# A change to a kernel

A Trainium2 kernel in raw Bass. Each change is traced through the code before it is run; then its result is given, and at the end why.

## The inputs

From the reference program:

~~~python
kernel_name = 'mk_sandwich_d1_jaxref_r4_55cc02'
~~~

The reference program's inputs, by name, type and shape:

~~~text
L0_attn_query: float32 [2, 2048, 256]
L0_attn_key_param: float32 [1, 32, 256]
L0_attn_Wq: float32 [256, 256]
L0_attn_bq: float32 [256]
L0_attn_Wk: float32 [256, 256]
L0_attn_bk: float32 [256]
L0_attn_Wv: float32 [256, 256]
L0_attn_bv: float32 [256]
L0_attn_Wo: float32 [256, 256]
L0_attn_bo: float32 [256]
L0_ffn_slot_query: float32 [1, 16, 256]
L0_ffn_d_Wq: float32 [256, 256]
L0_ffn_d_Wk: float32 [256, 256]
L0_ffn_d_Wv: float32 [256, 256]
L0_ffn_d_Wo: float32 [256, 256]
L0_ffn_d_bq: float32 [256]
L0_ffn_d_bk: float32 [256]
L0_ffn_d_bv: float32 [256]
L0_ffn_d_bo: float32 [256]
L0_ffn_c_Wq: float32 [256, 256]
L0_ffn_c_Wk: float32 [256, 256]
L0_ffn_c_Wv: float32 [256, 256]
L0_ffn_c_Wo: float32 [256, 256]
L0_ffn_c_bq: float32 [256]
L0_ffn_c_bk: float32 [256]
L0_ffn_c_bv: float32 [256]
L0_ffn_c_bo: float32 [256]
L0_ffn_e_ln_g: float32 [16, 256]
L0_ffn_e_ln_b: float32 [16, 256]
L0_ffn_e_W1: float32 [16, 256, 1024]
L0_ffn_e_b1: float32 [16, 1024]
L0_ffn_e_Wg: float32 [16, 256, 1024]
L0_ffn_e_bg: float32 [16, 1024]
L0_ffn_e_W2: float32 [16, 1024, 256]
L0_ffn_e_b2: float32 [16, 256]
~~~

## The kernel

This version passes the check below. Parts that the changes do not touch are left out, as marked.

~~~python
from contextlib import ExitStack
import concourse.bass as bass
from concourse import mybir
ALU = mybir.AluOpType
ACT = mybir.ActivationFunctionType
F32 = mybir.dt.float32
BF16 = mybir.dt.bfloat16
I32 = mybir.dt.int32
AX_X = mybir.AxisListType.X
P = 128
D = 256
C = D // P
NB, L = 2, 2048
NH, DH = 16, 16
NS = 32
NE, FF = 16, 1024
J = FF // P
TG = 4
GT = TG * P
NG = NB * L // GT
GB = L // GT
KT = L // P
HR = TG * NH
TOP = 8
EPS = 1e-5
FIXES = NS - TOP
EB = 3
CO = 4
SCALE = DH ** -0.5
def build(nc, A, out):
    with ExitStack() as ctx:
        def sb(name, shape, dt=F32):
            return ctx.enter_context(nc.sbuf_tensor(name, shape, dt))
        def sem(name):
            return ctx.enter_context(nc.semaphore(name))
        bank = [ctx.enter_context(nc.psum_tensor(f"bank{i}", [P, 512], F32)) for i in range(8)]
# ... lines 37 to 43 left out
        heads = sb("heads", [P, 2048])
# ... lines 45 to 50 left out
        R = len(slots_of)
        loads = ([(0, 0), (0, 1)] + [l for e in range(1, NE) for l in ((e, 0), (e, 1), (e - 1, 2))] + [(NE - 1, 2)])
        turn_of = {l: n for n, l in enumerate(loads)}
        scr = tuple(a.rearrange("p (h j s) -> p h j s", h=NH, j=KT) for a in (arena[:, 4096:12288], scr1[:, :]))
# ... lines 55 to 61 left out
        def fold(at, n, parts=P):
# ... lines 63 to 88 left out
        bcol = miscT[:, 128:146].rearrange("p (v m) -> p v m", m=2)
        ABQ, ABK, ABV, DBQ, DBK, DBV, CBQ, CBK, CBV = range(9)
        lift = sb("lift", [P, 3, 2])
# ... lines 92 to 98 stand in the diff
        mv = sb("mv", [P, 3, TG, 2])
        veps = sb("veps", [P, 3, TG])
        rstd = sb("rstd", [P, 3, TG])
# ... lines 102 to 106 left out
        above = sb("above", [P, TG * 512], BF16)
        top = sb("top", [P, HR, TOP])
        tau = sb("tau", [P, HR])
        cnt = sb("cnt", [P, HR])
# ... lines 111 to 113 left out
        tot = sb("tot", [P, 2, GB])
        ahead = sb("ahead", [P, NG])
        moved = sb("moved", [P, 32])
# ... lines 117 to 123 stand in the diff
        pmax = sb("pmax", [P, 2, GB + 1])
        asum = sb("asum", [P, 2])
        fade = sb("fade", [P, 2])
# ... lines 127 to 193 left out
        consts = sem("consts")
# ... lines 195 to 206 left out
        z_sb = sem("z_sb")
        topped = sem("topped")
        cum = sem("cum")
# ... lines 210 to 215 stand in the diff
        lowered = sem("lowered")
        signed = sem("signed")
        settled = sem("settled")
# ... lines 219 to 245 left out
        marked = sem("marked")
# ... lines 247 to 279 left out
        psH = bank[6][:, 0:D]
# ... lines 281 to 311 left out
        def _(sp):
# ... lines 313 to 350 left out
            sp.wait_ge(z_ps, NG * TG)
            sp.dma_start(abo, A['L0_attn_bo'].rearrange("(o d) -> o d", o=1).broadcast_to([P, D])).then_inc(abo_in, 16)
# ... lines 353 to 356 left out
            sp.wait_ge(a_ps, KT)
# ... lines 358 to 360 left out
            sp.wait_ge(settled, NB)
# ... lines 362 to 372 left out
            sp.wait_ge(a_ps, KT + 4)
            fetch(4)
            sp.wait_ge(a_ps, KT + 8)
            fetch(5)
            spill(4)
            sp.wait_ge(a_ps, KT + 12)
# ... lines 379 to 382 left out
            sp.wait_ge(a_ps, 2 * KT)
            fetch(8)
            spill(6)
            sp.wait_ge(o_ps, 2 * KT)
# ... lines 387 to 389 left out
            sp.wait_ge(x_new, NG)
# ... lines 391 to 394 left out
            sp.wait_ge(g_ps, KT // 2 + KT // 4)
            fetch(12)
            sp.wait_ge(pT_ps, KT)
            fetch(13)
            fetch(14)
            sp.wait_ge(g_ps, KT)
# ... lines 401 to 403 left out
            def restore(j):
                if j >= 2:
                    sp.wait_ge(back[j % 2], 16 * (j // 2))
                last = max(n for n in range(3 * NE) if slots_of[n % R] is slots_of[(0, 3, 7, 11)[j // 2]])
# ... lines 408 to 413 left out
            for j in range(NG):
                restore(j)
            for k, (j, lo, hi) in enumerate(portions):
                sp.wait_ge(c_out, k + 1)
                sp.dma_start(ot[:, j * TG + lo:j * TG + hi, :], co[j % CO][:, lo:hi, :]).then_inc(stored[j % CO], 16)
            for j in range(2):
                sp.wait_ge(back[j], 16 * NG // 2)
# ... lines 421 to 423 left out
        def _(pool):
            pool.memset(ident[:, :], 0.0).then_inc(consts, 1)
            pool.memset(mask[:, :], 1.0).then_inc(consts, 1)
            pool.memset(ones3[:, :], 1.0).then_inc(consts, 1)
            pool.memset(mhalf[:, :], -0.5).then_inc(consts, 1)
            pool.memset(tiny[:, :], -1e-30).then_inc(consts, 1)
# ... lines 430 to 436 stand in the diff
            n = 10 + TOP
            pool.wait_ge(consts, n)
            pool.affine_select(out=ident[:, :], in_=ident[:, :], compare_op=ALU.not_equal, fill=1.0, base=0,
                               pattern=[[-1, P]], channel_multiplier=1).then_inc(consts, 1)
            pool.affine_select(out=mask[:, :], in_=mask[:, :], compare_op=ALU.is_ge, fill=0.0, base=0,
                               pattern=[[-DH, 8]], channel_multiplier=1).then_inc(consts, 1)
            pool.wait_ge(consts, n + 2)
            pool.affine_select(out=mask[:, :], in_=mask[:, :], compare_op=ALU.is_ge, fill=0.0, base=DH - 1,
# ... lines 445 to 455 stand in the diff
            def roots(k, i):
                if k == 2 and not (isinstance(i, int) and i == 0):
                    hold(yn_ready, i * TG)
                hold(mean[k], i * TG + TG)
                pool.tensor_scalar(veps[:, k, :], mv[:, k, :, 1], EPS, None, ALU.add).then_inc(vare[k], 1)
                pool.tensor_scalar(shift[:, k, :], mv[:, k, :, 0], -1.0, None, ALU.mult).then_inc(vare[k], 1)
                pool.wait_ge(vare[k], i * 2 + 2)
                pool.tensor_tensor(rstd[:, k, :], veps[:, k, :], mhalf[:, :], ALU.pow).then_inc(root[k], 1)
                pool.wait_ge(root[k], i + 1)
                pool.tensor_tensor(shift[:, k, :], shift[:, k, :], rstd[:, k, :], ALU.mult).then_inc(rst[k], 1)
            def values(g, tiles=range(TG)):
                b = g // GB
# ... lines 468 to 476 stand in the diff
                z3 = scr[b][:, :, bass.ds(i * TG - b * KT, TG), :]
                pool.tensor_tensor(z3, z3, tauf[:, :].rearrange("p (h t) -> p h t", h=NH).unsqueeze(3)
# ... lines 479 to 488 stand in the diff
                pool.wait_ge(srst, 2 * b + 1)
                pool.tensor_tensor(srstd[:, :], sveps[:, :], mhalf[0:NE, 0:1], ALU.pow).then_inc(srst, 1)
            roots(0, 0)
            roots(0, 1)
            with pool.Fori(0, GB - 1) as i:
                subtract(i, 0)
                roots(0, i + 2)
                lower(i, 0)
            subtract(GB - 1, 0)
            roots(0, GB + 1)
# ... lines 499 to 520 stand in the diff
                values(g + 2, range(2, TG))
            roots(1, 6)
            roots(2, 6)
            roots(1, 7)
            roots(2, 7)
            pool.memset(hcol, 0.0).then_inc(consts, 1)
            slot_root(0)
            slot_root(1)
            def lay_by(it, q, first=False):
                if not first:
                    pool.wait_ge(up_ps, it * 3 + (q - 2))
                pool.tensor_copy(hcol[:, q, :, 0:NB], hidT[:, :, :, bass.ds(it * 3 + q, 1)].rearrange("p c b o -> p c (b o)"))\
                    .then_inc(hcol_ready, 1)
            pool.wait_ge(dve_part, PREP + 2 * MS)
            pool.wait_ge(consts, 17 + TOP)
            for q in range(EB):
                lay_by(0, q, first=True)
            pool.memset(ug, 0.0).then_inc(consts, 1)
# ... lines 539 to 549 left out
            def out_roots(k):
# ... lines 551 to 555 left out
                pool.tensor_scalar(veps[:, w, lo:hi], mv[:, w, lo:hi, 1], EPS, None, ALU.add).then_inc(c_vare, 1)
# ... lines 557 to 569 left out
        def _(act):
# ... lines 571 to 574 left out
            def norm_y(i, guard=True, tiles=range(TG)):
                act.wait_ge(rst[0], i + 1)
                if guard:
                    act.wait_ge(yT_ps, i)
                for t in tiles:
                    scaled(0, t, y[:, t, :], xin[:, t, :]).then_inc(y_ready, 1)
            def put_yT(i, guard=True):
                act.wait_ge(yT_ps, i + 1)
                if guard:
                    act.wait_ge(z_ps, i * TG)
                for c in range(C):
                    act.activation(yT[:, c, :], bT[c][:, :], ACT.Copy, bias=1.0).then_inc(yT_sb, 1)
            def put_scores(i, b, tiles):
                for t in tiles:
                    act.wait_ge(z_ps, i * TG + (t + 1))
# ... lines 590 to 599 stand in the diff
                act.activation(above[:, :].rearrange("p (h t s) -> p h t s", h=NH, t=TG),
                               scr[b][:, :, bass.ds(i * TG - b * KT, TG), :], ACT.Sign, bias=tiny[:, 0:1],
                               accum_out=ahead[:, bass.ds(i, 1)]).then_inc(signed, 1)
            def take_a(n):
                act.wait_ge(a_ps, n + 1)
                if n >= 2:
                    act.wait_ge(h_ps, n - 1)
                act.activation(aT[:, n % 2, :], bA[n % 2][:, :], ACT.Relu).then_inc(a_sb, 1)
            def take_h(n):
# ... lines 609 to 611 left out
                act.activation(hoT[:, n % 2, :, :].rearrange("p m n -> p (m n)"), psH, ACT.Copy).then_inc(h_sb, 1)
            def take_o(n):
                g = n // TG
                act.wait_ge(o_ps, n + 1)
# ... lines 616 to 624 stand in the diff
                if g >= GB:
                    act.wait_ge(g_ps, 2 * (g - GB) + 2)
                for t in range(TG):
                    scaled(2, t, yn[:, (g % GB) * TG + t, :], x[:, g * TG + t, :]).then_inc(yn_ready, 1)
            def put_norm(g):
                b, at = g // GB, (g % GB) * GT
                act.wait_ge(ynT_ps, g + 1)
                for c in range(C):
                    act.activation(ynT[:, b, c, at:at + GT], bT[c][:, :], ACT.Copy, bias=1.0).then_inc(ynT_sb, 1)
            def put_slot_scores(g):
                at = (g % GB) * GT
                for m in range(2):
                    act.wait_ge(s_ps, g * 2 + (m + 1))
                    act.activation(s_all[:, m, at:at + GT], bT[m][:, :], ACT.Copy).then_inc(s_sb, 1)
            def exponential(m):
                act.wait_ge(maxed, NMX)
                act.activation(s_all[:, m, :], s_all[:, m, :], ACT.Exp, bias=nmax[:, m:m + 1],
                               accum_out=ssum[:, m:m + 1]).then_inc(exped, 1)
            def exponential_of_part(late, m):
                act.wait_ge(maxed, NMX + (13 if late else 6))
                half = slice(2 * GT, 4 * GT) if late else slice(0, 2 * GT)
# ... lines 646 to 650 left out
            def put_probabilities(n):
                act.wait_ge(pT_ps, n + 1)
                if n >= 2:
                    act.wait_ge(g_ps, n - 1)
                act.activation(pT[:, n % 2, :], (bZ[1] if n < KT // 2 else bA[n % 2])[:, :], ACT.Copy).then_inc(pT_sb, 1)
# ... lines 656 to 662 left out
            put_scores(1, 0, range(2))
            with act.Fori(0, GB - 2) as i:
                clamp(i)
                mark(i)
                norm_y(i + 2)
                put_scores(i + 1, 0, range(2, TG))
                put_yT(i + 2)
                put_scores(i + 2, 0, range(2))
                signs(i, 0)
            clamp(2)
            mark(2)
            norm_y(4)
            put_scores(3, 0, range(2, TG))
            put_yT(4)
            put_scores(4, 1, range(2))
            signs(2, 0)
            clamp(3)
            mark(3)
# ... lines 681 to 791 stand in the diff
            put_probabilities(9)
            second_norm(6)
            norm_o(7)
            put_norm(6)
            put_probabilities(10)
            put_slot_scores(6)
            put_probabilities(11)
            second_norm(7)
            put_norm(7)
            put_slot_scores(7)
# ... lines 802 to 804 left out
            for n in range(12, 16):
                put_probabilities(n)
# ... lines 807 to 848 left out
        def _(pe):
# ... lines 850 to 867 left out
            def turn_a(n):
                b = n // KT
                if n % KT == 0:
                    pe.wait_ge(settled, b + 1)
                if n >= 2:
                    pe.wait_ge(a_sb, n - 1)
                w = scr[b].rearrange("p h j s -> p h (j s)")
                for k in range(4):
                    mm = pe.transpose(bA[n % 2][:, k * P:(k + 1) * P], w[:, n - b * NH, k * P:(k + 1) * P], ident[:, :])
                mm.then_inc(a_ps, 1)
            def mix(n):
                pe.wait_ge(a_sb, n + 1)
# ... lines 880 to 890 stand in the diff
                if n >= 1:
                    pe.wait_ge(o_sb, n)
                if n < KT:
                    pe.matmul(psO, ones3[:, :], ab3[:, :], start=True, stop=False)
                for m in range(2):
                    mm = pe.matmul(psO, hoT[:, n % 2, m, :], aWo[:, m, :], start=(m == 0 and n >= KT), stop=(m == 1))
# ... lines 897 to 904 left out
            def heads_of(g, steps=range(TG + 2)):
                for t in steps:
                    heads_step(g * TG + t, g * TG, g * TG + TG)
            def turn_norm(g):
                gb = g % GB
                pe.wait_ge(yn_ready, (g + 1) * TG)
                if g == 0:
                    pe.wait_ge(yT_sb, 2 * NG)
                else:
                    pe.wait_ge(s_sb, 2 * g)
                for t in range(TG):
                    for c in range(C):
                        mm = pe.transpose(bT[c][:, t * P:(t + 1) * P], yn[:, gb * TG + t, c::C], ident[:, :])
                mm.then_inc(ynT_ps, 1)
            def slot_scores(g):
                b, gb = g // GB, g % GB
                pe.wait_ge(ynT_sb, 2 * (g + 1))
                for m in range(2):
                    for c in range(C):
                        mm = pe.matmul(bT[m][:, :], Wd[:, c, m * P:(m + 1) * P], ynT[:, b, c, gb * GT:(gb + 1) * GT],
                                       start=(c == 0), stop=(c == C - 1))
                    mm.then_inc(s_ps, 1)
            def turn_p(n):
                b, k = n // (KT // 2), n % (KT // 2)
                if n in (0, 8, 12):
                    pe.wait_ge(exped, {0: 2, 8: 4, 12: 6}[n])
                if 1 <= n < 8:
                    pe.wait_ge(pT_sb, n)
                if n >= 10:
                    pe.wait_ge(pT_sb, n - 1)
                ps = bZ[1] if n < 8 else bA[n % 2]
                for u in range(2):
                    for m in range(2):
                        mm = pe.transpose(ps[:, (u * 2 + m) * P:(u * 2 + m + 1) * P],
                                          s_all[:, m, (2 * k + u) * P:(2 * k + u + 1) * P], ident[:, :])
                mm.then_inc(pT_ps, 1)
            def mix_p(n):
                pe.wait_ge(pT_sb, n + 1)
                if n == 8:
                    pe.wait_ge(o_sb, 2 * KT)
                if n == 12:
                    pe.wait_ge(part, 2)
                first, end = ((0, KT) if n < 8 else (0, 8) if n < 12 else (8, KT))
                for u in range(2):
                    kt = 2 * (n % (KT // 2)) + u
                    for c in range(C):
                        mm = pe.matmul((bZ[0] if n < 8 else bank[7])[:, c * 2 * P:(c + 1) * 2 * P], yn[:, kt, c::C],
                                       pT[:, n % 2, u * 2 * P:(u + 1) * 2 * P],
                                       start=(kt == first and c == 0), stop=(kt == end - 1 and c == C - 1))
                mm.then_inc(g_ps, 1)
# ... lines 955 to 978 left out
            pe.wait_ge(consts, 16 + TOP)
# ... lines 980 to 1025 left out
            scores_of(1, range(2))
            for i in range(GB):
                scores_of(i + 1, range(2, TG))
# ... lines 1029 to 1074 stand in the diff
            turn_norm(6)
            turn_p(10)
            mix_p(9)
            slot_scores(6)
            turn_p(11)
            mix_p(10)
            mix_p(11)
            to_slots(0, 0)
            turn_norm(7)
            pe.wait_ge(part, 2)
            for m in range(2):
                for c in range(C):
                    mm = pe.matmul(psH[:, m * P:(m + 1) * P], gT[:, c, m, :], dWv[:, c, m * P:(m + 1) * P],
# ... lines 1088 to 1090 left out
            slot_scores(7)
            to_slots(0, 2)
            pe.wait_ge(q_in, 16)
            pe.wait_ge(s_sb, 2 * NG)
# ... lines 1095 to 1116 left out
            def grow(e):
# ... lines 1118 to 1122 left out
                for c in range(C):
                    for k in range(4):
                        g, half = k // 2, k % 2
# ... lines 1126 to 1185 left out
            def scores(j):
                b = j // GB
                for t in range(TG):
# ... lines 1189 to 1192 left out
                    at = (j % GB) * GT + t * P
# ... lines 1194 to 1235 left out
        def _(v):
# ... lines 1237 to 1264 left out
            v.wait_ge(consts, 16 + TOP)
# ... lines 1266 to 1296 left out
            for m in range(2):
                own(v.tensor_scalar(aKT[:, m, :], bank[4][:, m * NS:(m + 1) * NS], bcol[:, ABK, m:m + 1], None, ALU.add), wait=m == 1)
            own(spread(bdK[:, 0, :, :], aKT[:, 0, :], masks), wait=False)
            spread(bdK[:, 1, :, :], aKT[:, 1, :], masks).then_inc(dve_part, 1)
            for m in range(2):
                own(v.tensor_copy(aKT4[:, m, :].rearrange("p (j s) -> p j s", j=4),
                                  aKT[:, m, :].unsqueeze(1).broadcast_to([P, 4, NS])), wait=False)
# ... lines 1304 to 1306 left out
            def fold_dispatch():
# ... lines 1308 to 1310 left out
                for m in range(2):
                    own(v.tensor_scalar(dQT[:, m, :], bank[4][:, 64 + m * NE:64 + (m + 1) * NE], bcol[:, DBQ, m:m + 1], None,
                                        ALU.add), wait=m == 1)
# ... lines 1314 to 1316 left out
                v.tensor_copy(vrep[:, :, :].rearrange("p h e -> p (h e)"), bank[6][:, 0:D]).then_inc(dve_part, 1)
            def keep_dispatch():
                v.wait_ge(pe_part, M_WD)
                v.tensor_copy(Wd[:, :, :].rearrange("p c n -> p (c n)"), bank[4][:, :]).then_inc(dve_part, 1)
# ... lines 1321 to 1326 stand in the diff
                    hold(z_sb, i * TG + (t + 1))
                    for h in range(NH):
                        mx = v.max(top[:, h * TG + t, :], bZ[t % 2][:, h * NS:(h + 1) * NS])
                    mx.then_inc(topped, 1)
            def threshold(i):
                v.wait_ge(topped, i * TG + TG)
                flat = top[:, :, :].rearrange("p r k -> p (r k)")
                v.tensor_tensor_scan(flat, chain[:, :, :].rearrange("p r k -> p (r k)"), flat, 0.0,
                                     ALU.mult, ALU.add).then_inc(cum, 1)
                v.wait_ge(cum, i * 3 + 1)
                v.scalar_tensor_tensor(out=top[:, :, :], in0=top[:, :, :], scalar=-1.0,
                                       in1=rk[:, :].unsqueeze(1).broadcast_to([P, HR, TOP]),
                                       op0=ALU.add, op1=ALU.mult).then_inc(cum, 1)
                v.wait_ge(cum, i * 3 + 2)
# ... lines 1341 to 1361 stand in the diff
                v.tensor_reduce(tot[:, 0, bass.ds(i - b * GB, 1)], cnt[:, :], AX_X, ALU.add).then_inc(newton, 1)
                v.reciprocal(rcnt[:, :], cnt[:, :]).then_inc(newton, 1)
                v.wait_ge(newton, at + 3)
                v.scalar_tensor_tensor(out=rcnt[:, :], in0=exc[:, :], scalar=-1.0, in1=rcnt[:, :],
                                       op0=ALU.add, op1=ALU.mult).then_inc(newton, 1)
                if not (isinstance(i, int) and i == 0):
                    v.wait_ge(lowered, i)
                v.wait_ge(newton, at + 4)
                v.tensor_tensor(tauf[:, :], tau[:, :], rcnt[:, :], ALU.add).then_inc(tau_ready, 1)
                if last:
                    v.wait_ge(tau_ready, i + 1)
                    v.tensor_tensor(scores_at(i, b), scores_at(i, b), tauf[:, :].rearrange("p (h t) -> p h t", h=NH)
# ... lines 1374 to 1380 stand in the diff
                v.tensor_tensor(tot[:, 1, :], tot[:, 1, :], tot[:, 0, :], ALU.not_equal).then_inc(checked, 1)
                v.wait_ge(checked, b * 5 + 2)
                v.tensor_reduce(moved[:, 0:1], tot[:, 1, :], AX_X, ALU.max).then_inc(checked, 1)
# ... lines 1384 to 1386 left out
                v.tensor_reduce(flagi[:, :], movedT[:, :], AX_X, ALU.max).then_inc(checked, 1)
                hold(checked, b * 5 + 5)
                parts = [v.value_load(flagi[32 * k:32 * k + 1, 0:1]) for k in range(4)]
                with v.If(parts[0] + parts[1] + parts[2] + parts[3] > 0):
                    with v.Fori(0, GB) as g:
                        z3 = scr[b][:, :, bass.ds(g * TG, TG), :]
                        with v.Fori(0, FIXES) as s:
                            at = g * (FIXES * 8) + s * 8 + b * (GB * FIXES * 8)
                            v.tensor_scalar(a3, z3, 0.0, None, ALU.is_gt).then_inc(fix, 1)
                            v.tensor_scalar(d3, z3, 0.0, None, ALU.max).then_inc(fix, 1)
                            v.wait_ge(fix, at + 2)
                            v.tensor_reduce(cnt[:, :], a3, AX_X, ALU.add).then_inc(fix, 1)
                            v.tensor_reduce(exc[:, :], d3, AX_X, ALU.add).then_inc(fix, 1)
                            v.wait_ge(fix, at + 4)
                            v.tensor_scalar(cnt[:, :], cnt[:, :], 1.0, None, ALU.max).then_inc(fix, 1)
                            v.wait_ge(fix, at + 5)
                            v.reciprocal(rcnt[:, :], cnt[:, :]).then_inc(fix, 1)
                            v.wait_ge(fix, at + 6)
                            v.scalar_tensor_tensor(out=rcnt[:, :], in0=exc[:, :], scalar=-1.0, in1=rcnt[:, :],
                                                   op0=ALU.add, op1=ALU.mult).then_inc(fix, 1)
                            v.wait_ge(fix, at + 7)
                            v.tensor_tensor(z3, z3, rcnt3, ALU.subtract).then_inc(fix, 1)
                            v.wait_ge(fix, at + 8)
                with v.Else():
                    v.sem_inc(fix, GB * FIXES * 8)
                v.tensor_copy(flag[:, :], moved[:, 0:1]).then_inc(settled, 1)
            def output_statistics(g):
                for t in range(TG):
                    v.wait_ge(o_sb, g * TG + (t + 1))
                    v.bn_stats(stats[:, 1, t, :], o[:, g % 2, t, :]).then_inc(stat[1], 1)
                v.wait_ge(stat[1], g * TG + TG)
                for t in range(TG):
                    v.bn_aggr(mv[:, 1, t, :], stats[:, 1, t, :]).then_inc(mean[1], 1)
            def keep_output(n):
                g, t = n // TG, n % TG
                v.wait_ge(o_ps, n + 1)
                v.tensor_tensor(o[:, g % 2, t, :], psO, abo, ALU.add).then_inc(o_sb, 1)
# ... lines 1424 to 1429 left out
            def join(g):
                v.wait_ge(o_norm, g * TG + TG)
                tiles = x[:, g * TG:(g + 1) * TG, :]
                v.tensor_tensor(tiles, tiles, o[:, g % 2, :, :], ALU.add).then_inc(x_new, 1)
                v.wait_ge(x_new, g + 1)
                if g > 0:
                    v.wait_ge(rst[2], g)
                statistics(2, g, lambda t: x[:, g * TG + t, :])
            def group_maximum(g):
                at = (g % GB) * GT
                for m in range(2):
                    v.wait_ge(s_sb, 2 * g + m + 1)
                    v.tensor_reduce(pmax[:, m, g % GB:g % GB + 1], s_all[:, m, at:at + GT], AX_X, ALU.max).then_inc(maxed, 1)
            def batch_maximum():
                v.wait_ge(maxed, NMX - 2)
                v.tensor_reduce(smax[:, :], pmax[:, :, 0:GB], AX_X, ALU.max).then_inc(maxed, 1)
                v.wait_ge(maxed, NMX - 1)
                v.tensor_scalar(nmax[:, :], smax[:, :], -1.0, None, ALU.mult).then_inc(maxed, 1)
            def early_maximum():
                v.wait_ge(maxed, NMX + 4)
                v.tensor_reduce(pmax[:, :, GB], pmax[:, :, 0:2], AX_X, ALU.max).then_inc(maxed, 1)
                v.wait_ge(maxed, NMX + 5)
                v.tensor_scalar(nmax[:, :], pmax[:, :, GB], -1.0, None, ALU.mult).then_inc(maxed, 1)
            def late_maximum():
                v.wait_ge(maxed, NMX + 10)
                v.tensor_reduce(smax[:, :], pmax[:, :, 2:GB + 1], AX_X, ALU.max).then_inc(maxed, 1)
# ... lines 1456 to 1458 left out
                v.tensor_tensor(fade[:, :], pmax[:, :, GB], smax[:, :], ALU.subtract).then_inc(maxed, 1)
# ... lines 1460 to 1464 left out
            def merge():
# ... lines 1466 to 1468 left out
                v.tensor_tensor(ssum[:, :], ssum[:, :], share[:, :], ALU.add).then_inc(merged, 1)
# ... lines 1470 to 1480 left out
            def to_slots(b, step):
                p0, s0 = PREP + b * ND, b * NSL
                if step == 0:
# ... lines 1484 to 1489 left out
                    v.wait_ge(g_ps, (b + 1) * (KT // 2))
# ... lines 1491 to 1507 left out
                elif step == 3:
                    v.wait_ge(pe_part, p0 + D_SLOT)
                    v.tensor_tensor(slot, bZ[0][0:NE, 0:D], sq[:, :], ALU.add).then_inc(slots, 1)
# ... lines 1511 to 1516 left out
                    v.tensor_scalar(hid, slot, smv[:, 0:1], srstd[:, 0:1], ALU.subtract, ALU.mult).then_inc(slots, 1)
# ... lines 1518 to 1520 left out
                    v.tensor_tensor(hid, hid, lnb, ALU.add).then_inc(dve_part, 1)
# ... lines 1522 to 1526 left out
            NW = 6
# ... lines 1528 to 1534 left out
            threshold(0)
            keep_dispatch()
# ... lines 1537 to 1543 stand in the diff
            batch_of_scores(0, 0)
            with v.Fori(1, GB - 1) as i:
                batch_of_scores(i, 0)
            batch_of_scores(GB - 1, 0)
            check(0)
# ... lines 1549 to 1582 stand in the diff
                    v.wait_ge(w_in2, 16 * N_W2)
# ... lines 1584 to 1590 stand in the diff
                    early_maximum()
                if n == 32:
                    join(6)
            to_slots(0, 0)
            join(7)
            group_maximum(6)
# ... lines 1597 to 1599 left out
            group_maximum(7)
# ... lines 1601 to 1611 left out
            for b in range(NB):
                own(v.tensor_tensor(slotT[:, :, b, :], slotT[:, :, b, :], b2T, ALU.add), wait=b == NB - 1)
# ... lines 1614 to 1616 left out
            def add_down(e):
                v.wait_ge(dnT_ps, e + 1)
                v.tensor_tensor(newT[:, :, :, bass.ds(e, 1)].rearrange("p c b o -> p c (b o)"),
                                bank[7][:, 0:C * NB].rearrange("p (c b) -> p c b", c=C),
                                slotT[:, :, :, bass.ds(e, 1)].rearrange("p c b o -> p c (b o)"), ALU.add).then_inc(down_sb, 1)
            def expert(h, k, first=False):
# ... lines 1623 to 1628 left out
                v.tensor_tensor(pre.rearrange("p g (a j) b -> p (g a) j b", a=2),
                                bank[3 + q][:, :].rearrange("p (j k x) -> p k j x", j=4, k=4)[:, :, :, 0:NB],
                                bT1[:, bass.ds(e, 1), :, :].rearrange("p o g (a j) -> p (o g a) j", a=2).unsqueeze(3)
                                .broadcast_to([P, 4, 4, NB]), ALU.add).then_inc(pred, 1)
# ... lines 1633 to 1636 left out
            v.wait_ge(consts, 18 + TOP)
# ... lines 1638 to 1644 left out
            for m in range(2):
                own(v.tensor_scalar(cKT[:, m, :, :], bank[0][:, m * 32:(m + 1) * 32].rearrange("p (b e) -> p b e", b=NB),
                                    bcol[:, CBK, m:m + 1], None, ALU.add), wait=m == 1)
# ... lines 1648 to 1650 left out
            for m in range(2):
                own(v.tensor_scalar(cVT[:, m, :, :], bank[5][:, 64 + m * 32:64 + (m + 1) * 32].rearrange("p (b e) -> p b e", b=NB),
                                    bcol[:, CBV, m:m + 1], None, ALU.add), wait=m == 1)
# ... lines 1654 to 1667 left out
            def soften(j, q):
                for u in range(2):
# ... lines 1670 to 1672 left out
                    v.tensor_reduce(cm, ps, AX_X, ALU.max).then_inc(c_max, 1)
# ... lines 1674 to 1676 left out
            def total(j, q, first=False):
                for u in range(2):
                    half = slice(u * 32, (u + 1) * 32)
# ... lines 1680 to 1700 left out
            def add_stream(k):
# ... lines 1702 to 1704 left out
                tiles = co[j % CO][:, lo:hi, :]
# ... lines 1706 to 1747 left out
~~~

## The check

Each version is built for the chip and then run in the instruction-level simulator with its race detector on. The run must end, and the outputs must be finite and agree with the reference within bounds. A version can fail by a data race, a semaphore race, a deadlock, NaN or inf, wrong values, a read of memory that it has not written, or a refusal by the build. The simulator fills memory that was never written with NaN and refuses most reads of bytes that still belong to an earlier tile.

## Change 1, to the kernel above

~~~diff
--- before.py
+++ after.py
@@ -92,7 +92,7 @@
         Wz = sb("Wz", [P, C, 512])
         Wd = sb("Wd", [P, C, D])
         vrep = sb("vrep", [P, NH, DH])
-        jmask = sb("jmask", [P, 2, 8])
+        jmask = sb("jmask", [P, 4])
         ab3 = sb("ab3", [3, D], BF16)
         cbo = sb("cbo", [P, D])
         stats = sb("stats", [P, 3, TG, 6])
@@ -117,7 +117,7 @@
         movedT = sb("movedT", [P, 32])
         flag = sb("flag", [P, 1])
         flagi = sb("flagi", [P, 1], I32)
-        bdh = heads[:, 0:1024].rearrange("p (t a n) -> p t a n", t=TG, a=2)
+        bdh = heads[:, 0:256].rearrange("p (t n) -> p t n", t=TG)
         aT = heads[:, 1024:2048].rearrange("p (q n) -> p q n", q=2)
         hoT = sb("hoT", [P, 2, 2, P])
         o = arena[:, 12288:14336].rearrange("p (q t d) -> p q t d", q=2, t=TG)
@@ -210,6 +210,7 @@
         diff = sem("diff")
         relued = sem("relued")
         newton = sem("newton")
+        folded = sem("folded")
         checked = sem("checked")
         fix = sem("fix")
         tau_ready = sem("tau_ready")
@@ -430,7 +431,7 @@
             pool.memset(moved[:, :], 0.0).then_inc(consts, 1)
             for k in range(TOP):
                 pool.memset(rk[:, k:k + 1], 1.0 / (k + 1)).then_inc(consts, 1)
-            pool.memset(jmask[:, :, :], 1.0).then_inc(consts, 1)
+            pool.memset(jmask[:, :], 1.0).then_inc(consts, 1)
             pool.memset(chain[:, :, 0], 0.0).then_inc(consts, 1)
             pool.memset(chain[:, :, 1:TOP], 1.0).then_inc(consts, 1)
             pool.memset(ones1, 1.0).then_inc(consts, 1)
@@ -445,11 +446,11 @@
                                pattern=[[DH, 8]], channel_multiplier=-1).then_inc(consts, 1)
             pool.wait_ge(consts, n + 3)
             pool.tensor_scalar(masks[:, :], mask[:, :], SCALE, None, ALU.mult).then_inc(consts, 1)
-            pool.affine_select(out=jmask[:, :, :], in_=jmask[:, :, :], compare_op=ALU.is_ge, fill=0.0, base=0,
-                               pattern=[[P, 2], [-NS, 8]], channel_multiplier=1).then_inc(consts, 1)
+            pool.affine_select(out=jmask[:, :], in_=jmask[:, :], compare_op=ALU.is_ge, fill=0.0, base=0,
+                               pattern=[[-NS, 4]], channel_multiplier=1).then_inc(consts, 1)
             pool.wait_ge(consts, n + 5)
-            pool.affine_select(out=jmask[:, :, :], in_=jmask[:, :, :], compare_op=ALU.is_ge, fill=0.0, base=NS - 1,
-                               pattern=[[-P, 2], [NS, 8]], channel_multiplier=-1).then_inc(consts, 1)
+            pool.affine_select(out=jmask[:, :], in_=jmask[:, :], compare_op=ALU.is_ge, fill=0.0, base=NS - 1,
+                               pattern=[[NS, 4]], channel_multiplier=-1).then_inc(consts, 1)
             def hold(s, value):
                 pool.wait_ge(s, value)
                 pool.nop(nofuse=True)
@@ -468,9 +469,9 @@
                 for t in tiles:
                     if g > 0:
                         pool.wait_ge(h_ps, g * TG + (t + 1 - TG))
-                    pool.tensor_tensor(bdh[:, t, :, :].rearrange("p a (j e) -> p (a j) e", e=DH),
-                                       vrep[:, g * TG + t - b * NH, :].unsqueeze(1).broadcast_to([P, 16, DH]),
-                                       jmask[:, :, :].rearrange("p a j -> p (a j)").unsqueeze(2).broadcast_to([P, 16, DH]),
+                    pool.tensor_tensor(bdh[:, t, :].rearrange("p (j e) -> p j e", e=DH),
+                                       vrep[:, g * TG + t - b * NH, :].unsqueeze(1).broadcast_to([P, 4, DH]),
+                                       jmask[:, :].unsqueeze(2).broadcast_to([P, 4, DH]),
                                        ALU.mult).then_inc(bd_ready, 1)
             def lower(i, b):
                 hold(tau_ready, i + 1)
@@ -479,10 +480,12 @@
                                    .broadcast_to([P, NH, TG, NS]), ALU.subtract).then_inc(lowered, 1)
             def subtract(i, b):
                 hold(cum, i * 3 + 3)
-                pool.tensor_tensor(d[:, :].rearrange("p (h t s) -> p h t s", h=NH, t=TG),
-                                   scr[b][:, :, bass.ds(i * TG - b * KT, TG), :],
-                                   tau[:, :].rearrange("p (h t) -> p h t", h=NH).unsqueeze(3)
-                                   .broadcast_to([P, NH, TG, NS]), ALU.subtract).then_inc(diff, 1)
+                for u in range(2):
+                    h = slice(u * NH // 2, (u + 1) * NH // 2)
+                    pool.tensor_tensor(d[:, :].rearrange("p (h t s) -> p h t s", h=NH, t=TG)[:, h, :, :],
+                                       scr[b][:, h, bass.ds(i * TG - b * KT, TG), :],
+                                       tau[:, :].rearrange("p (h t) -> p h t", h=NH)[:, h, :].unsqueeze(3)
+                                       .broadcast_to([P, NH // 2, TG, NS]), ALU.subtract).then_inc(diff, 1)
             def slot_root(b):
                 pool.wait_ge(smean, 2 * b + 2)
                 pool.tensor_scalar(sveps[:, :], smv[:, 1:2], EPS, None, ALU.add).then_inc(srst, 1)
@@ -499,22 +502,22 @@
             lower(GB - 1, 0)
             pool.wait_ge(dve_part, PREP)
             values(0)
+            pool.wait_ge(settled, 1)
             for i in range(GB, NG):
                 g = i - GB
                 subtract(i, 1)
                 if g > 0:
-                    roots(1, g - 1)
+                    values(g, range(2, TG))
                 if i + 2 < NG:
                     roots(0, i + 2)
                 if g > 0:
+                    roots(1, g - 1)
                     roots(2, g - 1)
                 if i < NG - 1:
                     lower(i, 1)
-                values(g + 1)
-            roots(1, 3)
-            roots(2, 3)
-            values(5)
-            for g in range(GB, NG - 2):
+                    values(g + 1, range(2))
+            values(GB)
+            for g in range(GB - 1, NG - 2):
                 roots(1, g)
                 values(g + 2, range(2))
                 roots(2, g)
@@ -590,10 +593,12 @@
                     act.activation(scr[b][:, :, bass.ds(i * TG + (t - b * KT), 1), :].rearrange("p h o s -> p (h o) s"),
                                    bZ[t % 2][:, :].rearrange("p (h s) -> p h s", h=NH), ACT.Copy).then_inc(z_sb, 1)
             def clamp(i):
-                act.wait_ge(diff, i + 1)
-                act.activation(d[:, :], d[:, :], ACT.Relu).then_inc(relued, 1)
+                for u in range(2):
+                    half = slice(u * 1024, (u + 1) * 1024)
+                    act.wait_ge(diff, i * 2 + (u + 1))
+                    act.activation(d[:, half], d[:, half], ACT.Relu).then_inc(relued, 1)
             def mark(i):
-                act.wait_ge(relued, i + 1)
+                act.wait_ge(relued, i * 2 + 2)
                 act.activation(above[:, :], d[:, :], ACT.Sign).then_inc(marked, 1)
             def signs(i, b):
                 act.wait_ge(lowered, i + 1)
@@ -616,9 +621,9 @@
                 if n % TG == 0 and g >= 2:
                     act.wait_ge(x_new, g - 1)
                 act.activation(o[:, g % 2, n % TG, :], psO, ACT.Copy).then_inc(o_sb, 1)
-            def norm_o(g):
+            def norm_o(g, tiles=range(TG)):
                 act.wait_ge(rst[1], g + 1)
-                for t in range(TG):
+                for t in tiles:
                     scaled(1, t, o[:, g % 2, t, :], o[:, g % 2, t, :]).then_inc(o_norm, 1)
             def second_norm(g):
                 act.wait_ge(rst[2], g + 1)
@@ -681,111 +686,121 @@
             norm_y(5)
             put_scores(4, 1, range(2, TG))
             put_yT(5)
-            put_scores(5, 1, range(1))
             signs(3, 0)
-            put_scores(5, 1, range(1, 2))
-            clamp(4)
+            put_scores(5, 1, range(2))
             take_a(0)
             take_a(1)
             take_h(0)
-            put_scores(5, 1, range(2, TG))
-            norm_y(6, tiles=range(2))
+            clamp(4)
             take_a(2)
             take_h(1)
             take_o(0)
+            put_scores(5, 1, range(2, 3))
+            norm_y(6, tiles=range(2))
+            put_scores(5, 1, range(3, TG))
+            take_a(3)
             norm_y(6, tiles=range(2, TG))
-            put_yT(6)
-            take_a(3)
             take_h(2)
             take_o(1)
-            put_scores(6, 1, range(2))
             take_h(3)
             take_o(2)
+            put_yT(6)
             take_o(3)
+            put_scores(6, 1, range(1))
             signs(4, 1)
-            clamp(5)
-            norm_o(0)
-            put_scores(6, 1, range(2, TG))
+            put_scores(6, 1, range(1, 2))
             take_a(4)
-            norm_y(7, tiles=range(2))
             take_a(5)
             take_h(4)
-            norm_y(7, tiles=range(2, TG))
+            clamp(5)
             take_a(6)
             take_h(5)
             take_o(4)
-            put_yT(7)
+            put_scores(6, 1, range(2, 3))
+            norm_y(7, tiles=range(2))
+            put_scores(6, 1, range(3, TG))
             take_a(7)
             take_h(6)
             take_o(5)
-            second_norm(0)
-            put_scores(7, 1, range(2))
+            norm_o(0)
             take_h(7)
             take_o(6)
+            norm_y(7, tiles=range(2, TG))
+            take_o(7)
+            put_yT(7)
+            second_norm(0)
+            put_scores(7, 1, range(1))
             put_norm(0)
-            take_o(7)
             signs(5, 1)
-            clamp(6)
-            put_slot_scores(0)
-            norm_o(1)
-            put_scores(7, 1, range(2, TG))
+            put_scores(7, 1, range(1, 2))
             take_a(8)
             take_a(9)
             take_h(8)
+            clamp(6)
             take_a(10)
             take_h(9)
             take_o(8)
+            put_slot_scores(0)
+            put_scores(7, 1, range(2, 3))
+            norm_o(1, range(2))
             take_a(11)
             take_h(10)
             take_o(9)
-            second_norm(1)
+            norm_o(1, range(2, TG))
+            put_scores(7, 1, range(3, TG))
             take_h(11)
             take_o(10)
+            take_o(11)
+            second_norm(1)
             put_norm(1)
-            take_o(11)
             signs(6, 1)
-            clamp(7)
-            put_slot_scores(1)
-            norm_o(2)
             take_a(12)
             take_a(13)
             take_h(12)
+            clamp(7)
+            mark(7)
             take_a(14)
             take_h(13)
             take_o(12)
+            put_slot_scores(1)
+            norm_o(2, range(2))
             take_a(15)
             take_h(14)
             take_o(13)
+            norm_o(2, range(2, TG))
             take_h(15)
             take_o(14)
             take_o(15)
             signs(7, 1)
             second_norm(2)
-            put_norm(2)
-            norm_o(3)
-            put_slot_scores(2)
-            second_norm(3)
             for n in range(KT, 2 * KT + 2):
                 if n < 2 * KT:
                     take_a(n)
                 if KT < n <= 2 * KT:
                     take_h(n - 1)
-                if n == 17:
+                if n == 16:
+                    put_norm(2)
+                if n == 18:
+                    put_slot_scores(2)
+                    norm_o(3)
+                if n == 19:
+                    second_norm(3)
+                if n == 20:
                     put_norm(3)
-                if n == 18:
+                if n == 21:
                     put_slot_scores(3)
-                if n in (20, 21):
-                    exponential(n - 20)
-                if 22 <= n < 30:
-                    put_probabilities(n - 22)
+                if n in (23, 24):
+                    exponential(n - 23)
+                if 25 <= n < 33:
+                    put_probabilities(n - 25)
                 if n in (22, 26, 30):
                     norm_o(n // TG - 1)
-                if n in (24, 28):
-                    second_norm(n // TG - 2)
-                if n in (25, 29):
-                    put_norm(n // TG - 2)
-                if n in (26, 30):
-                    put_slot_scores(n // TG - 2)
+                if n in (25, 28):
+                    second_norm(4 if n == 25 else 5)
+                if n in (26, 29):
+                    put_norm(4 if n == 26 else 5)
+                if n in (27, 30):
+                    put_slot_scores(4 if n == 27 else 5)
             for m in range(2):
                 exponential_of_part(False, m)
             put_probabilities(8)
@@ -880,11 +895,10 @@
                 pe.wait_ge(bd_ready, n + 1)
                 if n >= 1:
                     pe.wait_ge(h_sb, n)
-                for m in range(2):
-                    for half in range(2):
-                        mm = pe.matmul(psH[:, m * P:(m + 1) * P], bdh[:, n % TG, half, :],
-                                       aT[:, n % 2, (2 * m + half) * P:(2 * m + half + 1) * P],
-                                       start=(half == 0), stop=(half == 1))
+                quarter = aT[:, n % 2, :].rearrange("p (m a n) -> p m a n", m=2, a=2)
+                for a in range(2):
+                    mm = pe.matmul(psH[64 * a:64 * a + 64, :], bdh[:, n % TG, :], quarter[:, :, a, :],
+                                   start=True, stop=True)
                 mm.then_inc(h_ps, 1)
             def project(n):
                 pe.wait_ge(h_sb, n + 1)
@@ -1029,46 +1043,45 @@
                 turn_y(i + 2)
                 scores_of(i + 2, range(2))
             pe.wait_ge(dve_part, PREP)
-            heads_of(0, range(2))
+            heads_of(0, range(3))
             scores_of(5, range(2, TG))
-            heads_of(0, range(2, 3))
+            heads_of(0, range(3, 4))
             turn_y(6)
-            heads_of(0, range(3, 4))
+            heads_of(0, range(4, TG + 2))
             scores_of(6, range(2))
-            heads_of(0, range(4, TG + 2))
+            heads_of(1, range(3))
             scores_of(6, range(2, TG))
-            heads_of(1, range(3))
+            heads_of(1, range(3, TG + 2))
             turn_y(7)
-            heads_of(1, range(3, 4))
+            turn_norm(0)
             scores_of(7, range(2))
-            heads_of(1, range(4, 5))
-            turn_norm(0)
-            heads_of(1, range(5, TG + 2))
             slot_scores(0)
+            heads_of(2, range(3))
             scores_of(7, range(2, TG))
-            heads_of(2, range(5))
+            heads_of(2, range(3, TG + 2))
             turn_norm(1)
-            heads_of(2, range(5, TG + 2))
             slot_scores(1)
             heads_of(3)
-            turn_norm(2)
-            slot_scores(2)
             for n in range(KT, 2 * KT + 2):
                 heads_step(n, KT, 2 * KT)
+                if n == 16:
+                    turn_norm(2)
                 if n == 17:
+                    slot_scores(2)
+                if n == 20:
                     turn_norm(3)
-                if n == 18:
+                if n == 21:
                     slot_scores(3)
                 if n == 22:
                     pe.wait_ge(w_in2, 16 * N_W2)
-                if 22 <= n < 30:
-                    turn_p(n - 22)
-                if 22 < n <= 30:
-                    mix_p(n - 23)
-                if n in (25, 29):
-                    turn_norm(n // TG - 2)
-                if n in (26, 30):
-                    slot_scores(n // TG - 2)
+                if 25 <= n < 33:
+                    turn_p(n - 25)
+                if 25 < n <= 33:
+                    mix_p(n - 26)
+                if n in (26, 29):
+                    turn_norm(4 if n == 26 else 5)
+                if n in (27, 30):
+                    slot_scores(4 if n == 27 else 5)
             turn_p(8)
             turn_p(9)
             mix_p(8)
@@ -1321,6 +1334,7 @@
             rows = [P, NH, TG, NS]
             d3 = d[:, :].rearrange("p (h t s) -> p h t s", h=NH, t=TG)
             a3 = above[:, :].rearrange("p (h t s) -> p h t s", h=NH, t=TG)
+            a2 = above[:, :].rearrange("p (r s) -> p r s", s=NS)
             rcnt3 = rcnt[:, :].rearrange("p (h t) -> p h t", h=NH).unsqueeze(3).broadcast_to(rows)
             def sort_top(i, tiles):
                 for t in tiles:
@@ -1341,21 +1355,26 @@
                 v.tensor_reduce(tau[:, :], top[:, :, :], AX_X, ALU.max).then_inc(cum, 1)
             def scores_at(i, b):
                 return scr[b][:, :, bass.ds(i * TG - b * KT, TG), :]
-            def settled_steps(i, marks):
-                return i * NW if marks else GB * NW + (i - GB) * (NW + 1)
-            def count(i, marks):
-                v.wait_ge(relued, i + 1)
+            def steps_ahead(i, b):
+                return i * NW if b == 0 else GB * NW + (i - GB) * (NW + 1)
+            def count(i, b, marks):
+                v.wait_ge(relued, i * 2 + 2)
                 if not marks:
                     v.wait_ge(signed, i)
                     v.tensor_scalar(above[:, :], d[:, :], 0.0, None, ALU.is_gt).then_inc(newton, 1)
                 v.tensor_reduce(exc[:, :], d3, AX_X, ALU.add).then_inc(newton, 1)
                 if marks:
-                    v.wait_ge(marked, i + 1)
+                    v.wait_ge(marked, i + 1 if b == 0 else GB + 1)
                 else:
-                    v.wait_ge(newton, settled_steps(i, marks) + 1)
-                v.tensor_reduce(cnt[:, :], a3, AX_X, ALU.add).then_inc(newton, 1)
+                    v.wait_ge(newton, steps_ahead(i, b) + 1)
+                for k, half in enumerate((NS // 2, NS // 4)):
+                    if k > 0:
+                        v.wait_ge(folded, 2 * i + k)
+                    v.tensor_tensor(a2[:, :, 0:half], a2[:, :, 0:half], a2[:, :, half:2 * half], ALU.add).then_inc(folded, 1)
+                v.wait_ge(folded, 2 * i + 2)
+                v.tensor_reduce(cnt[:, :], a2[:, :, 0:NS // 4], AX_X, ALU.add).then_inc(newton, 1)
             def settle(i, b, marks, last=False):
-                at = settled_steps(i, marks) + (2 if marks else 3)
+                at = steps_ahead(i, b) + (2 if marks else 3)
                 v.wait_ge(newton, at)
                 v.tensor_scalar(cnt[:, :], cnt[:, :], 1.0, None, ALU.max).then_inc(newton, 1)
                 v.wait_ge(newton, at + 1)
@@ -1374,7 +1393,7 @@
                                     .unsqueeze(3).broadcast_to(rows), ALU.subtract).then_inc(lowered, 1)
             def check(b):
                 v.wait_ge(signed, GB * (b + 1))
-                v.wait_ge(newton, settled_steps(GB * (b + 1), b == 0))
+                v.wait_ge(newton, steps_ahead(GB * (b + 1) - 1, b) + NW)
                 v.tensor_scalar(tot[:, 1, :], ahead[:, b * GB:(b + 1) * GB], float(HR * NS), 0.5, ALU.add, ALU.mult)\
                     .then_inc(checked, 1)
                 v.wait_ge(checked, b * 5 + 1)
@@ -1537,7 +1556,7 @@
             def batch_of_scores(i, b, last=False):
                 first_statistics(i + 2)
                 sort_top(i + 1, range(2))
-                count(i, True)
+                count(i, b, True)
                 settle(i, b, True, last)
                 sort_top(i + 1, range(2, TG))
                 threshold(i + 1)
@@ -1549,34 +1568,35 @@
             v.wait_ge(x_in, 16)
             for i in range(GB, NG):
                 g = i - GB
-                if g > 1:
-                    output_statistics(g - 1)
                 if i + 2 < NG:
                     first_statistics(i + 2)
                 if i + 1 < NG:
+                    v.wait_ge(cum, i * 3 + 3)
                     sort_top(i + 1, range(2))
-                if g == 1:
+                if g > 0:
                     output_statistics(g - 1)
-                count(i, False)
+                count(i, 1, i == NG - 1)
                 if 0 < g < 3:
                     join(g - 1)
-                settle(i, 1, False, last=i == NG - 1)
+                settle(i, 1, i == NG - 1, last=i == NG - 1)
                 if g == 3:
                     join(g - 1)
                 if i + 1 < NG:
                     sort_top(i + 1, range(2, TG))
+                    if g == 2:
+                        group_maximum(0)
                     threshold(i + 1)
-                if 1 < g < 3:
-                    group_maximum(g - 2)
+            check(1)
             output_statistics(3)
-            check(1)
             group_maximum(1)
-            join(3)
-            group_maximum(2)
             v.wait_ge(abo_in, 16)
             for n in range(KT + 2, 2 * KT + 2):
                 keep_output(n - 2)
+                if n == 18:
+                    join(3)
                 if n == 19:
+                    group_maximum(2)
+                if n == 22:
                     group_maximum(3)
                     batch_maximum()
                 if n == 22:
@@ -1584,7 +1604,7 @@
                     own(v.tensor_tensor(sq[:, :], sq[:, :], dbo, ALU.add))
                 if n in (23, 27):
                     join(n // TG - 1)
-                if n == 27:
+                if n == 28:
                     group_maximum(4)
                 if n == 31:
                     group_maximum(5)
~~~

### Trace

1. Diff by hunk.
- `jmask` becomes `[P, 4]`, and `bdh` becomes `heads[:, 0:256]`, 64 columns per tile.
- New semaphore `folded`.
- The jmask memset and its two affine_selects are reshaped.
- `values` writes 64 columns. `subtract` becomes two halves, so `diff` rises by 2.
- The Pool loop gains a wait on `settled` 1, and `values`/`roots` are reordered.
- `clamp` works in halves, so `relued` rises by 2; `mark` waits accordingly. `norm_o` takes tiles.
- The ACT stream is reordered, and its loop over n = 16..33 shifts.
- `mix` writes two 64-partition parts of `psH` in bank 6.
- The PE order shifts with it.
- DVE gets `a2`, `steps_ahead`, folds in `count`, and new places for `check`, `join` and `group_maximum`.

2. Does `mix` still compute the same thing? The old mask set j = (p + 128a)//32, so half 0 fed rows 0-63 and half 1 fed rows 64-127. The new mask has j = p//32 in 0..3. Part `a` multiplies by `quarter[:, :, a, :]`, which is aT columns (2m + a)*128 + n. The output is `psH[64 * a:64 * a + 64, :]`, 256 columns. The values agree. Each part has `start=True` over quadrants {0,1} and then {2,3}. The Trainium skill's PSUM page says a zero region is the bank × the written quadrants, so neither clears the other. One increment on the last matmul suffices, since matmuls complete in order.

3. Is a `bdh` slot rewritten too early? `values` waits `h_ps >= g * TG + (t + 1 - TG)`. For g=1, t=0 that is 1, meaning mix(0) is done with slot 0. Columns 0:256 do not reach aT at 1024.

4. Do the halves of `d` line up? `d` is (h t s), so eight heads are 8*4*32 = 1024 columns, the same as clamp's half. For i=0, `diff` waits are 1 and 2; for i=4 they are 9 and 10; for i=7 they are 15 and 16. `relued` reaches 16, which count(7) and mark(7) await. The counts close.

5. Folding: `a2` is [64 rows, 32]. 0:16 += 16:32, then 0:8 += 8:16, then a reduce over 8. The entries are 0/1, so bf16 holds the sums exactly. `folded` waits for i=0 are 1 and 2; for i=7 they are 15 and 16. The next ACT write of `above` is `signs`, after `lowered` i+1, and that follows the count.

6. `newton`: batch 0 adds 6 per group, giving 24. Groups 4-6 add 7 each, giving 45. Group 7 uses marks and adds 6, giving 51. `check(1)` waits `steps_ahead(7, 1) + NW` = 45 + 6 = 51. `marked` is 4 after batch 0 and mark(7) makes it 5 = `GB + 1`. Closed.

7. Does Pool's `wait_ge(settled, 1)` block anything that check(0) needs? check(0) needs `signed` 4, hence lower(3,0), which Pool issued earlier; roots(0,5) was too. No cycle. The wait also keeps subtract(4) from writing `d` during the repair loop.

8. Batch 0 heads, merged across engines. ACT's `clamp(4)` needs subtract(4), with `cum` 15 from threshold(4). take_a(2) needs `h_ps` 1 from mix(0). norm_y(6) needs roots(0,6), placed before lower(4). norm_o(0) needs output_statistics(0), which v issues after `z_sb` 26; ACT supplies that before take_a(4). turn_norm(0) needs `yT_sb` 16 and `yn_ready` 4, both issued by ACT before `put_scores(7, 1, range(1))`. Groups 6 and 7 follow the same shape: values(3, range(2)) gives `bd_ready` 14 before subtract(7). No cycle appears up to n=16.

9. Loop n = 16..22. turn_norm(2) at 16 needs `yn_ready` 12, from second_norm(2) before the loop. norm_o(3) on ACT is at 18; join(3) on v at n=18 comes after keep_output(16), and second_norm(3) is at 19. turn_norm(3) at 20 has `yn_ready` 16. group_maximum(3) and batch_maximum at v n=22 precede exponential at 23. These progress.

10. Loop n = 23..27: the probabilities moved by three steps, from 22 to 25, while second_norm(4) moved by one, from 24 to 25. Does second_norm(4) still come late enough? It contains `if g >= GB:` `act.wait_ge(g_ps, 2 * (g - GB) + 2)`, which for g=4 is `g_ps >= 2`. `g_ps` rises once per mix_p: `mm.then_inc(g_ps, 1)` stands after the u loop, and `v.wait_ge(g_ps, (b + 1) * (KT // 2))` agrees. So mix_p(1) must have completed.

11. What does mix_p(1) need? `pe.wait_ge(pT_sb, n + 1)` gives `pT_sb >= 2`, i.e. put_probabilities(1). On ACT, n=25 issues put_probabilities(0), then `if n in (25, 28): second_norm(...)`, which waits. put_probabilities(1) belongs to n=26, behind that wait on the same in-order engine. So `pT_sb` stays at 1.

12. Could PE supply it in another order? PE n=26 runs turn_p(1), mix_p(0) (`g_ps` = 1), then turn_norm(4), which waits `yn_ready >= 20`, itself from second_norm(4). mix_p(1) is at n=27. So there are two closed cycles, and steps 10-11 alone suffice. Before the change, ACT had issued put_probabilities(0), (1) and (2) by n=24, and PE reached mix_p(1) at its n=24 with no turn_norm(4) in the way, so `g_ps` 2 was reachable.

13. Remaining places. second_norm(5) at n=28 wants `g_ps` 4, i.e. mix_p(3) and `pT_sb` 4. ACT has issued probabilities 0..3 by then, but PE's mix_p(3) is at n=29 and turn_norm(5) at n=29 follows it, so that one would pass. v's group_maximum(4) at 28 is never reached usefully. The bodies of `heads_step` and parts of `keep_output` are left out; neither can raise `pT_sb` for put_probabilities(1) ahead of ACT's stalled wait.

14. Weighing: arithmetic, masks, folds and counts close. The three-dimensional moving operand of `mix` is a small build risk. The stall at ACT n=25 does not depend on timing: `g_ps` 2 needs `pT_sb` 2, which lies behind the wait for `g_ps` 2. The forecast is a deadlock.

Verdict before the run: it deadlocks (chance of passing: 3 in 100).

### Result

The version deadlocked.

~~~text
DeadlockException: Deadlock detected!
simulate(): machine quiescent with 12 timeline(s) still parked — deadlock:
  Core 0: ACT waits for PE, PE waits for ACT.
  The program has branches, so an instruction said to be still to come may never run.
  Core 0: ACT is stuck at I-1329 (Activation, kernel.py:577): g_ps (Sem163) is 1 and must be >= 2. PE I-2377 (Matmult, kernel.py:965) would add 1, but comes 26 instructions after I-2345, where PE is stuck; 14 more instructions would add to it.
  Core 0: PE is stuck at I-2345 (EventSemaphore, just before kernel.py:931): yn_ready (Sem154) is 16 and must be >= 20. ACT I-1329 (Activation, kernel.py:577) would add 1, but ACT is stuck at it; 15 more instructions would add to it.
  Core 0: DVE is stuck at I-4743 (TensorTensor, kernel.py:1442): o_ps (Sem150) is 25 and must be >= 26. PE I-2367 (Matmult, kernel.py:910) would add 1, but com
~~~

## Why change 1 failed

Another version passed the same check. Against the failing version:

~~~diff
--- before.py
+++ after.py
@@ -795,12 +795,12 @@
                     put_probabilities(n - 25)
                 if n in (22, 26, 30):
                     norm_o(n // TG - 1)
-                if n in (25, 28):
-                    second_norm(4 if n == 25 else 5)
-                if n in (26, 29):
-                    put_norm(4 if n == 26 else 5)
-                if n in (27, 30):
-                    put_slot_scores(4 if n == 27 else 5)
+                if n in (27, 29):
+                    second_norm(4 if n == 27 else 5)
+                if n in (28, 30):
+                    put_norm(4 if n == 28 else 5)
+                if n in (29, 31):
+                    put_slot_scores(4 if n == 29 else 5)
             for m in range(2):
                 exponential_of_part(False, m)
             put_probabilities(8)
@@ -1078,10 +1078,10 @@
                     turn_p(n - 25)
                 if 25 < n <= 33:
                     mix_p(n - 26)
-                if n in (26, 29):
-                    turn_norm(4 if n == 26 else 5)
-                if n in (27, 30):
-                    slot_scores(4 if n == 27 else 5)
+                if n in (28, 30):
+                    turn_norm(4 if n == 28 else 5)
+                if n in (29, 31):
+                    slot_scores(4 if n == 29 else 5)
             turn_p(8)
             turn_p(9)
             mix_p(8)
@@ -1604,9 +1604,9 @@
                     own(v.tensor_tensor(sq[:, :], sq[:, :], dbo, ALU.add))
                 if n in (23, 27):
                     join(n // TG - 1)
-                if n == 28:
+                if n == 30:
                     group_maximum(4)
-                if n == 31:
+                if n == 32:
                     group_maximum(5)
                     early_maximum()
                 if n == 32:
~~~

On ACT at n=25, `put_probabilities(n - 25)` issues only probability 0, raising `pT_sb` to 1. The same trip then enters `second_norm(4 if n == 25 else 5)`, whose `act.wait_ge(g_ps, 2 * (g - GB) + 2)` asks for 2 at g=4. The second `g_ps` increment comes from mix_p(1), which waits for `pT_sb` 2. That value comes from put_probabilities(1) at n=26, behind the stalled ACT instruction.

PE closes a second cycle. At n=26 it runs mix_p(0), giving `g_ps` 1, then turn_norm(4), which waits for `yn_ready` 20. mix_p(1) stands at n=27. The message shows exactly `g_ps` 1 and `yn_ready` 16. DVE, waiting for `o_ps` 26, is a consequence.

The same `g_ps` wait was safe in the passing kernel: probabilities 0 to 2 were issued by ACT n=24, and mix_p(1) ran at PE n=24, before turn_norm(4) at 25.

The repair moves second_norm(4) to 27 and turn_norm(4) to 28, so mix_p(1) at PE n=27 precedes both needs. Both moves are required, and they cure the cycle. The DVE delays follow the later slot scores.

The deciding rule comes from the code: a wait must not stand ahead, on its own queue, of work that its value needs. A chip would hang too, though not run: the Trainium skill's page on debugging hangs names unsatisfiable semaphore waits.

The trace in hindsight. The forecast was right. Steps 10 and 11 decided it, and step 12 found the PE half; the message confirms both, with `g_ps` 1 against 2 and `yn_ready` 16 against 20. Step 13's view that group 5 at n=28 "would pass" rests on `heads_step`, whose body is left out, and stays not run: the repair moves that call to 29 as well. The passing version settles in the build the small build risk of `mix`'s three-dimensional moving operand, and only in the simulator that the folds and the doubled `diff` and `relued` counts close.

To carry over. When unrolled per-trip schedules are shifted by different amounts, recompute for each moved call the trip that supplies every semaphore value it waits for, on both engines. Check that no supplier stands behind the wait on the waiting engine or behind a peer wait fed by it.
